# A change to a kernel

A Trainium2 kernel in raw Bass for eight cores. Each change is traced through the code before it is run; then its result is given, and at the end why.

## The inputs

From the reference program:

~~~python
kernel_name = 'mk_hybrid_d1_jaxref_r8_c9af60'
~~~

The reference program's inputs, by name, type and shape, before any split over the cores:

~~~text
L0_attn_a_hidden_states: float32 [8, 256, 128]
L0_attn_a_in_proj_w: float32 [512, 128]
L0_attn_a_conv_w: float32 [256, 1, 4]
L0_attn_a_conv_b: float32 [256]
L0_attn_a_A_log: float32 [4]
L0_attn_a_dt_w: float32 [4, 256]
L0_attn_a_dt_b: float32 [4]
L0_attn_a_B_w: float32 [256, 256]
L0_attn_a_C_w: float32 [256, 256]
L0_attn_a_D: float32 [4]
L0_attn_a_ln_w: float32 [256]
L0_attn_a_ln_b: float32 [256]
L0_attn_a_out_proj_w: float32 [128, 256]
L0_attn_b_W_DQ: float32 [64, 8]
L0_attn_b_W_UQ: float32 [8, 64]
L0_attn_b_W_DKV: float32 [128, 8]
L0_attn_b_W_UKV: float32 [16, 128]
L0_attn_b_W_QR: float32 [64, 8]
L0_attn_b_W_KR: float32 [64, 8]
L0_attn_b_W_O: float32 [8, 8]
L0_attn_b_q_norm_w: float32 [8]
L0_attn_b_k_norm_w: float32 [8]
L0_ffn_shared_w1: float32 [512, 128]
L0_ffn_shared_w2: float32 [128, 512]
L0_ffn_experts_w1: float32 [8, 512, 128]
L0_ffn_experts_w2: float32 [8, 128, 512]
L0_ffn_gate_w: float32 [8, 128]
~~~

## The kernel

This version passes the check below. Parts that the changes do not touch are left out, as marked.

~~~python
from contextlib import ExitStack
import numpy as np
import concourse.bass as bass
from concourse import mybir
F32 = mybir.dt.float32
F32R = mybir.dt.float32r
BF16 = mybir.dt.bfloat16
U32 = mybir.dt.uint32
I32 = mybir.dt.int32
ALU = mybir.AluOpType
ACT = mybir.ActivationFunctionType
AX = mybir.AxisListType
CORES = 8
P = 128
# ... lines 15 to 17 left out
def hybrid_kernel(nc, x, front_w, mamba_w, moe_w, latent_w, low_w, w_o_t, out):
    C, D = x.shape[1], x.shape[2]
    T = C * P
    KI, NH, TAPS = 2, 4, 4
    DI = KI * P
    HP = DI // NH
# ... lines 24 to 26 left out
    H = 16
    HD = D // H
# ... lines 29 to 31 left out
    NSEC = 4
# ... lines 33 to 37 left out
    assert C == 2 and D == P and HALF == T and NE == 8
    with ExitStack() as ctx:
        def sb(name, shape, dt=F32, stack=ctx):
            return stack.enter_context(nc.sbuf_tensor(name, shape, dt))
        def sem(name):
            return ctx.enter_context(nc.semaphore(name))
        PS = ctx.enter_context(nc.psum_tensor("PS", [P, 8, 512], F32))
        X = sb("X", [P, C, D])
# ... lines 46 to 49 left out
        xn = sb("xn", [P, C, D])
# ... lines 51 to 60 left out
        front_s = sb("front_s", [P, front_w.shape[1]])
        mamba_s = sb("mamba_s", [P, mamba_w.shape[1]])
        latent_s = sb("latent_s", [P, 3 * HD])
        low_s = sb("low_s", [64, 4 * HD])
        w_o_s = sb("w_o_s", [HD, HD])
# ... lines 66 to 69 left out
        w_in_s = field(front_s, 2 * DI)
        conv_w_s = field(front_s, KI * TAPS).rearrange("p (k t) -> p k t", k=KI)
        conv_b_s = field(front_s, KI)
        skip_s = field(front_s, KI)
        at[0] = 0
        dt_w_s = field(mamba_s, KI * NH).rearrange("p (k h) -> p k h", k=KI)
        bc_s = field(mamba_s, 2 * KI * DI)
        w_out_s = field(mamba_s, KI * D).rearrange("p (k n) -> p k n", k=KI)
        gate_w_s = field(mamba_s, NE)
        a_log_s, dt_b_s = (field(mamba_s, NH) for _ in range(2))
        ln_ws_s, ln_bs_s = (field(mamba_s, KI) for _ in range(2))
        qn_s, kn_s = (field(mamba_s, HD) for _ in range(2))
        small = sb("small", [HD, NSEC * HD])
        av = sb("av", [HD, HD])
# ... lines 84 to 102 left out
        gates = sb("gates", [P, NE, C])
        gates_t = sb("gates_t", [C * NE, P])
        gates_d = [nc.dram_tensor(f"gates_d{m}", (C * NE, P), F32).ap() for m in range(2)]
        mamba = ExitStack()
        raw = sb("raw", [P, 1 + NE, 2, HID], stack=mamba)
        xn_t = sb("xn_t", [P, TAPS - 1 + T], stack=mamba)
        w_tap = sb("w_tap", [P, TAPS, P], stack=mamba)
        conv_o = sb("conv_o", [P, T], stack=mamba)
        xs_t = sb("xs_t", [P, KI, T], stack=mamba)
# ... lines 112 to 118 stand in the diff
        c_t = sb("c_t", [P, KI, T], stack=mamba)
        skip_d = sb("skip_d", [P, KI, P], stack=mamba)
        wo_w = sb("wo_w", [P, KI, D], stack=mamba)
        wo_b = sb("wo_b", [P, KI, D], stack=mamba)
        z_t = sb("z_t", [P, C, DI], stack=mamba)
        dec = sb("dec", [P, NH, DEC], stack=mamba)
        mix = sb("mix", [P, NH, DEC], stack=mamba)
        yst = sb("yst", [P, C, 6], stack=mamba)
        ymv = sb("ymv", [P, C, 2], stack=mamba)
        ylg = sb("ylg", [P, C], stack=mamba)
        yrs = sb("yrs", [P, C], stack=mamba)
        gated = sb("gated", [P, C, DI], stack=mamba)
        g_t = sb("g_t", [P, C, DI], stack=mamba)
        mamba.close()
# ... lines 133 to 152 left out
        s_x = sem("s_x"); s_front = sem("s_front"); s_mw = sem("s_mw"); s_aw = sem("s_aw"); s_out = sem("s_out")
# ... lines 154 to 158 left out
        s_zero = sem("s_zero"); s_xn_ps = sem("s_xn_ps"); s_xnt_a = sem("s_xnt_a"); s_xnt_d = sem("s_xnt_d")
        s_xc_ps = sem("s_xc_ps"); s_z_ps = sem("s_z_ps");
        s_tap_row = sem("s_tap_row"); s_w_tap = sem("s_w_tap"); s_tap = sem("s_tap")
        s_z = sem("s_z"); s_zt_ps = sem("s_zt_ps"); s_zt = sem("s_zt"); s_wo = sem("s_wo");
        s_skip = sem("s_skip"); s_v_ps = sem("s_v_ps")
        s_xs = sem("s_xs"); s_ea = sem("s_ea")
        s_nabs = sem("s_nabs"); s_u = sem("s_u"); s_lg = sem("s_lg")
        s_la = sem("s_la"); s_ab = sem("s_ab"); s_b_ps = sem("s_b_ps"); s_c_ps = sem("s_c_ps"); s_xr_ps = sem("s_xr_ps")
        s_bt = sem("s_bt"); s_ct = sem("s_ct"); s_xdt = sem("s_xdt")
        s_ab_ps = sem("s_ab_ps"); s_dec = sem("s_dec"); s_g_ps = sem("s_g_ps"); s_mix = sem("s_mix")
        s_y_ps = sem("s_y_ps"); s_yst = sem("s_yst"); s_ymv = sem("s_ymv"); s_ylg = sem("s_ylg"); s_yrs = sem("s_yrs")
        s_ob_ps = sem("s_ob_ps"); s_gated = sem("s_gated"); s_gt_ps = sem("s_gt_ps"); s_gt = sem("s_gt"); s_o_ps = sem("s_o_ps")
# ... lines 171 to 178 left out
        m_gated = pair("m_gated"); m_acc = pair("m_acc"); m_acc_ps = pair("m_acc_ps"); m_res = pair("m_res")
        s_aw_ps = sem("s_aw_ps"); s_small = sem("s_small"); s_qrow = sem("s_qrow"); s_small2 = sem("s_small2")
# ... lines 181 to 190 left out
        EARLY = 4
        def rows(c):
            return slice(c * P, (c + 1) * P)
        def m_banks(g):
            return (0, 6) if g == 0 else (4, 2)
        def e_banks(g):
            return (0, 6) if g < NG - 1 else (4, 2)
        def o_bank(g):
            return 7 if g < NG - 1 else 3
        def chunks(n):
            return [slice(0, 2 * T)] if n < UNITS - 1 else [slice(0, T), slice(T, 2 * T)]
        def whole(n, cols):
            return PS[:, n % RING, cols] if n < UNITS - 1 else h_last[:, cols]
        DOWN_BANKS = (4, 6, 7, 5)
# ... lines 205 to 212 stand in the diff
        picked = picks[:, 32:32 + C * NE].rearrange("p (c e) -> p c e", c=C)
        ln_rs = [PS[:, 3 - c, 511:512] for c in range(C)]
        turned = PS[:, 6:6 + C, 0:P]
        def projected(bank, n):
            return PS[:, bank:bank + n, :].rearrange("p i (c n) -> p (i c) n", c=C)[:, :, 0:NSEC * HG * HD]
        def section(b, s):
            n = HG * HD
            return projected(2 * b, 2)[:, :, s * n:(s + 1) * n].rearrange("p t (j e) -> p t j e", j=HG)
        def part(t, b):
            return t[:, TILES // 2 * b:TILES // 2 * (b + 1), :, :]
        def slots(pad, b, first, n):
            return part(pad, b)[:, :, :, first * HD:(first + n) * HD].rearrange("p t j (a e) -> p (t j) a e", a=n)
        def wide(t, b, n):
# ... lines 226 to 232 stand in the diff
            for k in range(1 + NE):
                sp.dma_start(raw[:, k, :, :], moe_w[k]).then_inc(s_raw[k], 16)
            for m in range(2):
                sp.wait_ge(m_gates_t[m], 1)
                sp.dma_start(gates_d[m], gates_t[:, :]).then_inc(m_gates_d[m], 16)
                sp.wait_ge(m_gates_d[m], 16)
                for i, (e0, e1) in enumerate(((0, 2), (2, NE))):
# ... lines 240 to 248 stand in the diff
                pool.wait_ge(s_hi_a, 2 * k + part + 1)
                pool.tensor_tensor(w_lo[:, k, part, :], raw[:, k, part, :], w_hi[:, k, part, :].bitcast(F32),
                                   ALU.subtract).then_inc(s_w_lo, 1)
            def constants():
                pool.memset(ident[:, :], 0.0).then_inc(s_const, 1)
                pool.wait_ge(s_const, 1)
                pool.affine_select(out=ident[:, 0:P], in_=ident[:, 0:P], compare_op=ALU.not_equal, fill=1.0,
                                   base=0, pattern=[[-1, P]], channel_multiplier=1).then_inc(s_ident, 1)
                pool.memset(head_of[:, :], 1.0).then_inc(s_const, 1)
                pool.wait_ge(s_ident, 1)
                pool.tensor_copy(rep8[:, :, :], ident[0:HD, 0:HD].unsqueeze(1).broadcast_to((HD, H, HD))).then_inc(s_rep, 1)
# ... lines 260 to 266 left out
                pool.tensor_tensor(head_in[:, :], head_of[:, 0:2 * HG], head_of[:, 2 * HG:H], ALU.add).then_inc(s_head_in, 1)
                pool.wait_ge(s_head_in, 1)
                pool.tensor_tensor(head_in[:, 0:HG], head_in[:, 0:HG], head_in[:, HG:2 * HG], ALU.add).then_inc(s_head_in, 1)
            def masks():
                pool.iota(iota_i[:, :], pattern=[[1, NE]], base=0, channel_multiplier=0).then_inc(s_const, 1)
                pool.wait_ge(s_const, 5)
                pool.wait_ge(s_zero, 3)
                pool.tensor_copy(iota[:, :], iota_i[:, :]).then_inc(s_const, 1)
                pool.affine_select(out=mask_ts[:, :, :], in_=mask_ts[:, :, :], compare_op=ALU.is_ge, fill=MASKED,
                                   base=0, pattern=[[0, 4], [-1, P]], channel_multiplier=1).then_inc(s_const, 1)
                pool.affine_select(out=mask_st[:, :, :], in_=mask_st[:, :, :], compare_op=ALU.is_ge, fill=MASKED,
# ... lines 278 to 284 stand in the diff
                pool.wait_ge(s_mw, 16)
                for t, by in ((wo_b, ln_bs_s), (wo_w, ln_ws_s)):
                    for k in range(KI):
                        pool.tensor_scalar(t[:, k, :], w_out_s[:, k, :], by[:, k:k + 1], None, ALU.mult).then_inc(s_wo, 1)
            def query_row():
                pool.wait_ge(s_small, 3)
                pool.tensor_tensor(small[:, 3 * HD:4 * HD], small[:, 3 * HD:4 * HD], qn_s[0:HD, :], ALU.mult).then_inc(s_qrow, 1)
            def attention_weights():
                pool.wait_ge(s_wrep, 1)
                pool.wait_ge(s_head_in, 2)
                pool.tensor_tensor(w_all[:, :, :, :], wa_rep[:, :].rearrange("p (s e) -> p s e", s=NSEC).unsqueeze(2)
                                   .broadcast_to((P, NSEC, HG, HD)),
                                   head_in[:, 0:HG].unsqueeze(1).unsqueeze(3).broadcast_to((P, NSEC, HG, HD)),
                                   ALU.mult).then_inc(s_wall, 1)
# ... lines 299 to 307 left out
            def late_keys():
                pool.wait_ge(s_pads, 6)
                pool.wait_ge(s_kt, 1)
                for j in range(HG):
                    lanes = slice(SLOT * j, SLOT * (j + 1))
# ... lines 313 to 315 left out
                for c, at_ in enumerate((0, T)):
                    pool.wait_ge(s_exp, 2 * g + c + 1)
                    pool.affine_select(out=probs[:, g % 3, :, at_:at_ + P], in_=probs[:, g % 3, :, at_:at_ + P],
                                       compare_op=ALU.is_ge, fill=0.0, base=0, pattern=pairs,
                                       channel_multiplier=-1).then_inc(s_seen, 1)
            constants()
            mamba_weights()
            masks()
            output_weights()
# ... lines 325 to 331 stand in the diff
            attention_pads()
            late_keys()
            pool.wait_ge(s_kz_p, HG)
            for g in range(NG - 1):
                hide_future(g)
        @block.scalar
        def _(act):
            def both_logs():
                act.preload_act_table_set("natural_log_exp_and_others")
            def ln_root(n):
                for c in range(C):
                    act.wait_ge(s_mv, C * n + c + 1)
                    act.activation(ln_lg[:, c:c + 1], ln_mv[:, c, 1:2], ACT.Ln, bias=LN_EPS).then_inc(s_ln_lg, 1)
                    act.wait_ge(s_ln_lg, C * n + c + 1)
                    act.activation(ln_rs[c], ln_lg[:, c:c + 1], ACT.Exp, scale=-0.5).then_inc(s_rs, 1)
            def round_high(k, part):
# ... lines 348 to 360 stand in the diff
                act.activation(xs_t[:, 1, :], conv_o[:, :], ACT.Silu).then_inc(s_xs, 1)
                act.wait_ge(s_z_ps, 1)
                act.activation(z_act[:, :, :], PS[:, 4, :].rearrange("p (c n) -> p c n", c=C), ACT.Silu).then_inc(s_z, 1)
                both_logs()
                act.wait_ge(s_nabs, 1)
                act.activation(u[:, :, :], nabs[:, :, :], ACT.Exp).then_inc(s_u, 1)
                act.wait_ge(s_u, 1)
                act.activation(lg[:, :, :], u[:, :, :], ACT.Ln, bias=1.0).then_inc(s_lg, 1)
                act.wait_ge(s_mw, 16)
                act.activation(ea[:, :], a_log_s, ACT.Exp).then_inc(s_ea, 1)
                act.wait_ge(s_la, 1)
                act.activation(AB[:, :, :], la[:, :, :], ACT.Exp, scale=-1.0).then_inc(s_ab, 1)
# ... lines 373 to 393 stand in the diff
                    act.wait_ge(s_ylg, c + 1)
                    act.activation(yrs[:, c:c + 1], ylg[:, c:c + 1], ACT.Exp, scale=-0.5).then_inc(s_yrs, 1)
# ... lines 396 to 401 stand in the diff
                act.copy(wa_rep[:, :], PS[:, 7, 0:NSEC * HD]).then_inc(s_wrep, 1)
                ln_root(1)
                act.preload_act_table(ACT.Silu)
            def moe_act(m):
                if m == 1:
                    ln_root(3)
                    act.preload_act_table(ACT.Silu)
                def hidden(n):
                    act.wait_ge(m_up[m], n + 1)
# ... lines 411 to 417 left out
                act.copy(xt[:, :].rearrange("p (c t) -> p c t", c=C), turned).then_inc(m_xt[m], 1)
# ... lines 419 to 422 left out
                for n in range(2, UNITS):
                    hidden(n)
                    if m == 0 and n in range(3, 3 + 2 * (NE - EARLY)):
                        round_high(EARLY + 1 + (n - 3) // 2, (n - 3) % 2)
            def attn_act():
                both_logs()
                ln_root(2)
                for c in range(C):
                    act.wait_ge(s_xa_ps, c + 1)
                    act.copy(xa_t[:, rows(c)], turned[:, c, :]).then_inc(s_xat, 1)
# ... lines 433 to 442 left out
                def key_high(b):
                    act.wait_ge(s_k2, b + 1)
                    act.copy(slots(k_pad, b, 0, 2).bitcast(F32R), wide(k2, b, 2)).then_inc(s_khi, 1)
                def query_high(b):
                    act.wait_ge(s_q1, b + 1)
                    act.copy(slots(q_pad, b, 0, 3)[:, :, 0:3:2, :].bitcast(F32R), wide(q1, b, 2)).then_inc(s_qhi, 1)
                def value_columns(b):
                    act.wait_ge(s_k2, b + 1)
                    act.copy(part(v_pad, b)[:, :, :, 0:HD], section(b, 2)).then_inc(s_v, 1)
                def turned_keys(g):
                    act.wait_ge(s_kt_ps, 1)
                    for j in range(HG // 2):
                        lanes = slice(SLOT * j, SLOT * (j + 1))
                        act.copy(k_z[lanes, g, j, :], PS[lanes, 4, g * T:(g + 1) * T]).then_inc(s_kz_a, 1)
                def turned_queries(g):
                    act.wait_ge(s_qt_ps, 1)
                    act.copy(q_t[:, 0, g, :], PS[:, 7, g * T:(g + 1) * T]).then_inc(s_qt, 1)
                def queries_out(g):
                    act.wait_ge(s_q2_ps, g + 1)
                    act.copy(q_t[:, 1, g, :], PS[:, 3, 0:T]).then_inc(s_q2, 1)
                def values_out(g):
                    act.wait_ge(s_pv, g + 1)
                    act.copy(o_t[:, g, :], PS[:, o_bank(g), 0:T]).then_inc(s_ot, 1)
# ... lines 466 to 483 left out
                act.copy(k_t[:, :, :], PS[:, 5, :].rearrange("p (g t) -> p g t", g=2)).then_inc(s_kt, 1)
                act.wait_ge(s_qt_ps, 2)
                act.copy(q_t[:, 0, 2:NG, :], PS[:, 3, :].rearrange("p (g t) -> p g t", g=2)).then_inc(s_qt, 1)
                act.wait_ge(s_kt, 1)
                for j in range(HG):
                    lanes = slice(SLOT * j, SLOT * (j + 1))
                    act.copy(k_z[lanes, 2, j, :], k_t[lanes, 0, :]).then_inc(s_kz_a, 1)
# ... lines 491 to 498 left out
                    act.wait_ge(s_e_ps, 2 * g + 1)
                    act.activation(probs[:, g % 3, :, 0:T], PS[:, wide_:wide_ + 2, :].rearrange("p k (j t) -> p (k j) t", j=2),
                                   ACT.Exp).then_inc(s_exp, 1)
                    act.wait_ge(s_e_ps, 2 * g + 2)
                    act.activation(probs[:, g % 3, :, T:DEC], PS[:, narrow, :].rearrange("p (j t) -> p j t", j=HG),
                                   ACT.Exp).then_inc(s_exp, 1)
                values_out(NG - 1)
            mamba_act()
# ... lines 507 to 512 stand in the diff
            def keep_clock(n, bank):
                for _ in range(n):
# ... lines 515 to 526 stand in the diff
                keep_clock(1, 7)
# ... lines 528 to 536 stand in the diff
                    first = TAPS - 1 + c * P
                    mm = pe.matmul(PS[:, 4, c * DI:(c + 1) * DI], xn_t[:, first:first + P], w_in_s[:, DI:2 * DI],
                                   start=True, stop=True)
                mm.then_inc(s_z_ps, 1)
                def rows_of_x(k):
# ... lines 542 to 557 stand in the diff
                    return pe.matmul(PS[:, bank, place * T:(place + 1) * T], bc_s[:, first:first + P], xs_t[:, k, :],
                                     start=k == 0 and place == 0, stop=k == KI - 1 and (place == 1 or bank > 0))
                def turned_decays(half):
                    for h in (2 * half, 2 * half + 1):
                        for c in range(C):
                            at_ = (h % 2) * T + c * P
# ... lines 564 to 579 stand in the diff
                lanes = [slice(HP * i, HP * (i + 1)) for i in range(2)]
                for k in range(KI):
                    pe.wait_ge(s_ct, k + 1)
                    for i in range(2):
                        pe.matmul(PS[:, 4 + 2 * k + i, 0:T], b_t[lanes[i], k, 0:P], c_t[lanes[i], k, :], start=True, stop=True)
                    for i in range(2):
                        pe.matmul(PS[:, 4 + 2 * k + i, T:DEC], b_t[lanes[i], k, P:T], c_t[lanes[i], k, P:T],
                                  start=True, stop=True).then_inc(s_g_ps, 1)
                pe.wait_ge(s_skip, KI)
# ... lines 589 to 601 stand in the diff
                    own = slice(h * HP, (h + 1) * HP)
                    m0 = pe.matmul(PS[:, 0, own], mix[:, h, 0:P], xdt[:, 0, own], start=False, stop=last)
                    if last:
                        m0.then_inc(s_y_ps, 1)
                    pe.matmul(PS[:, 1, own], mix[:, h, P:T], xdt[:, 0, own], start=False, stop=False)
                    m1 = pe.matmul(PS[:, 1, own], mix[:, h, T:DEC], xdt[:, 1, own], start=False, stop=last)
                m1.then_inc(s_y_ps, 1)
                for c in range(C):
# ... lines 610 to 623 stand in the diff
                for c in range(C):
                    pe.wait_ge(s_gated, c + 1)
                    for k in range(KI):
# ... lines 627 to 632 stand in the diff
                    for k in range(KI):
                        mm = pe.matmul(PS[:, 5 + c, 0:D], g_t[:, c, k * P:(k + 1) * P], wo_w[:, k, :],
                                       start=k == 0, stop=k == KI - 1)
                    mm.then_inc(s_o_ps, 1)
                pe.wait_ge(s_small2, 1)
                pe.wait_ge(s_qrow, 1)
# ... lines 639 to 645 stand in the diff
                        pe.wait_ge(s_wrep, 1)
                    for c in range(C):
                        pe.wait_ge(s_xn, C * (1 + 2 * m) + c + 1)
                        pe.transpose(turned[:, c, :], xn[:, c, :], eye).then_inc(m_xt_ps, 1)
                def up_weights(n, i):
                    e, h = n // 2, n % 2
                    return (w[:, e, 0, (2 * h + i) * P:(2 * h + i + 1) * P] for w in (w_hi, w_lo))
                def up_from_high(n, i):
                    o, (hi, lo) = PS[:, n % RING, i * T:(i + 1) * T], up_weights(n, i)
# ... lines 655 to 687 left out
                def logits_of_rows():
                    pe.wait_ge(m_xt[m], 1)
                    for c in range(C):
                        mm = pe.matmul(PS[:, 7, c * NE:(c + 1) * NE], xt[:, rows(c)], gate_w_s, start=True, stop=True)
# ... lines 692 to 716 left out
                for c in range(C):
                    pe.matmul(PS[:, 6 + c, 0:P], acc[:, rows(c)], eye, start=True, stop=False)
                for c in range(C):
                    pe.wait_ge(m_gated[m], NE + c + 1)
                    pe.matmul(PS[:, 6 + c, 0:P], gy[:, NE % 2, rows(c)], eye, start=False, stop=True).then_inc(m_acc_ps[m], 1)
            def attn_pe():
                keep_clock(9, 0)
# ... lines 724 to 727 left out
                for half in range(2):
                    for c in range(C):
                        pe.wait_ge(s_xat, c + 1)
                        for i in (2 * half, 2 * half + 1):
                            strip = slice(i * SLOT, (i + 1) * SLOT)
                            mm = pe.matmul(PS[:, i, c * 2 * P:c * 2 * P + NSEC * HG * HD], xa_t[strip, rows(c)],
                                           w_all[strip, :, :, :].rearrange("p s j e -> p (s j e)"), start=True, stop=True)
                    mm.then_inc(s_qkvm_ps, 1)
                keep_clock(11, 5)
# ... lines 737 to 768 left out
                def second_maxima(g):
                    wide = m_banks(g)[0]
                    for b in range(2):
                        both = PS[:, wide + b, :].rearrange("p (j t) -> p j t", j=2)
                        for c in range(C):
                            mm = pe.matmul(both[:, :, rows(c)], q_t[:, 0, g, P:T], k_z[:, g, 2 * b:2 * b + 2, rows(c)],
# ... lines 775 to 810 left out
                def values(g):
                    if 0 < g < NG - 1:
                        pe.wait_ge(s_ot, g)
                    for c in range(C):
# ... lines 815 to 818 left out
                        for j in range(HG):
                            strip = slice(SLOT * j, SLOT * (j + 1))
# ... lines 821 to 836 left out
                keep_clock(3, 5)
# ... lines 838 to 866 left out
                for half in range(2):
                    for i in range(2):
# ... lines 869 to 873 left out
                        for c in range(C):
                            mm = pe.transpose(PS[:, 4 * half + c, i * P:(i + 1) * P], o_t[:, g, rows(c)], eye)
                    mm.then_inc(s_or, 1)
                keep_clock(12, 6)
# ... lines 878 to 881 left out
        @block.vector
        def _(dve):
            def tile_stats(n, c):
                dve.bn_stats(ln_st[:, c, :], X[:, c, :]).then_inc(s_stats, 1)
                dve.wait_ge(s_stats, C * n + c + 1)
                dve.bn_aggr(ln_mv[:, c, :], ln_st[:, c, :]).then_inc(s_mv, 1)
            def normalise(n):
                for c in range(C):
                    dve.wait_ge(s_rs, C * n + c + 1)
# ... lines 891 to 897 stand in the diff
                for delay in range(1, TAPS):
                    dve.wait_ge(s_tap, delay)
                    dve.scalar_tensor_tensor(conv_o[:, delay:T], PS[:, 3, 0:T - delay],
                                             conv_w_s[:, 1, TAPS - 1 - delay:TAPS - delay], conv_o[:, delay:T],
# ... lines 902 to 907 stand in the diff
                dve.wait_ge(s_u, 1)
                dve.tensor_scalar(w, u[:, :, :], 1.0, None, ALU.add)
                dve.drain()
                dve.scalar_tensor_tensor(e_w, w, -1.0, u[:, :, :], ALU.add, ALU.subtract)
                dve.drain()
                dve.tensor_tensor(r_w, vp[:, :, :], e_w, ALU.subtract)
                dve.wait_ge(s_lg, 1)
                dve.drain()
                dve.tensor_tensor(DT, lg[:, :, :], r_w, ALU.add)
                dve.wait_ge(s_ea, 1)
                dve.drain()
                dve.tensor_tensor(la[:, :, :], DT, ea[:, :].unsqueeze(1).broadcast_to((P, C, NH)), ALU.mult).then_inc(s_la, 1)
                dve.tensor_copy(DT_s[:, :, :], DT)
                dve.drain()
                dve.wait_ge(s_xr_ps, 1)
                dve.tensor_tensor(heads(xdt[:, :, :]), heads(x_rows),
                                  DT_s[:, :, :].unsqueeze(3).broadcast_to((P, C, NH, HP)), ALU.mult).then_inc(s_xdt, 1)
            def heads(t):
                return t.rearrange("p c (h e) -> p c h e", h=NH)
            def decays():
                def decay(h):
                    dve.wait_ge(s_ab_ps, h // 2 + 1)
                    a = PS[:, 2 + h // 2, (h % 2) * T:(h % 2 + 1) * T]
                    dve.tensor_tensor_scan(dec[:, h, 0:T], a, ident[:, :], 0.0, ALU.mult, ALU.add)
                    dve.tensor_tensor_scan(dec[:, h, T:DEC], a[:, P:T], ident[:, 0:P], 0.0, ALU.mult, ALU.add).then_inc(s_dec, 1)
                def weigh(h):
# ... lines 934 to 944 stand in the diff
                    dve.bn_stats(yst[:, c, :], PS[:, c, 0:DI]).then_inc(s_yst, 1)
                for c in range(C):
                    dve.wait_ge(s_yst, c + 1)
                    dve.bn_aggr(ymv[:, c, :], yst[:, c, :]).then_inc(s_ymv, 1)
                for c in range(C):
                    dve.wait_ge(s_ymv, c + 1)
                    dve.scalar_tensor_tensor(gated[:, c, :], PS[:, c, 0:DI], ymv[:, c, 0:1], z_act[:, c, :],
                                             ALU.subtract, ALU.mult).then_inc(s_gated, 1)
            def mamba_dve():
                dve.memset(still[:, :], 0.0).then_inc(s_zero, 1)
# ... lines 955 to 971 stand in the diff
                                         kn_s.unsqueeze(1).broadcast_to((P, HG, HD)), ALU.mult, ALU.mult).then_inc(s_rowk, 1)
                step_sizes()
                decays()
                gate_rows()
                dve.wait_ge(s_ob_ps, C)
                dve.tensor_tensor(X[:, :, :], X[:, :, :], PS[:, 4, 0:C * D].rearrange("p (c n) -> p c n", c=C),
                                  ALU.add).then_inc(s_x1, 1)
                dve.wait_ge(s_yrs, C)
                dve.wait_ge(s_x1, 1)
                for c in range(C):
                    dve.wait_ge(s_o_ps, c + 1)
                    dve.scalar_tensor_tensor(X[:, c, :], PS[:, 5 + c, 0:D], yrs[:, c:c + 1], X[:, c, :],
                                             ALU.mult, ALU.add).then_inc(s_x1, 1)
# ... lines 985 to 987 left out
            def moe_dve(m):
                normalise(1 + 2 * m)
                for c in range(C):
                    dve.wait_ge(m_xt_ps, C * m + c + 1)
                    dve.tensor_copy(XH[:, rows(c)], turned[:, c, :]).then_inc(m_xh[m], 1)
# ... lines 993 to 995 left out
                def low(n):
# ... lines 997 to 1000 left out
                def best():
# ... lines 1002 to 1006 left out
                    dve.drain()
                    dve.tensor_copy(top_s, top[:, :, 0:2])
                    dve.drain()
# ... lines 1010 to 1012 left out
                def pick_experts():
                    dve.drain()
                    dve.tensor_copy(top_if, top_i[:, :, 0:2])
                    dve.wait_ge(s_const, 9)
                    dve.drain()
                    for i in range(2):
                        dve.tensor_tensor(pick[:, i, :, :], iota[:, :].unsqueeze(1).broadcast_to((P, C, NE)),
                                          top_if[:, :, i:i + 1].broadcast_to((P, C, NE)), ALU.is_equal)
                def gate_rows():
                    dve.wait_ge(m_th[m], 1)
                    for i in range(2):
                        dve.tensor_scalar(top_p[:, i, :], th[:, :], 0.5 - i, 0.5, ALU.mult, ALU.add)
                    dve.drain()
                    for i in range(2):
                        dve.tensor_tensor((pick[:, 0, :, :], picked)[i], pick[:, i, :, :],
                                          top_p[:, i, :].unsqueeze(2).broadcast_to((P, C, NE)), ALU.mult)
                    dve.drain()
                    dve.tensor_tensor(gates[:, :, :].rearrange("p e c -> p c e"), pick[:, 0, :, :], picked,
                                      ALU.add).then_inc(m_gates[m], 1)
                def gate(e):
                    dve.wait_ge(m_down[m], 2 * (e + 1))
                    o = PS[:, down_bank(e), 0:T]
                    if e == 0:
                        dve.tensor_copy(acc[:, :], o).then_inc(m_acc[m], 1)
                        dve.drain().then_inc(m_gated[m], 1)
# ... lines 1038 to 1042 left out
                    dve.tensor_tensor(gy[:, e % 2, :], gates_b[:, e - 1, :], o, ALU.mult).then_inc(m_gated[m], 1)
                def add(e):
                    dve.wait_ge(m_gated[m], e + 1)
                    dve.wait_ge(m_acc[m], e)
                    dve.tensor_tensor(acc[:, :], acc[:, :], gy[:, e % 2, :], ALU.add).then_inc(m_acc[m], 1)
                low(0)
                best()
                low(1)
                pick_experts()
                low(2)
                gate_rows()
                low(3)
# ... lines 1055 to 1057 left out
                for n in range(4, UNITS):
# ... lines 1059 to 1062 left out
                    low(n)
                    if n in expert_at:
                        add(expert_at[n])
                gate(NE - 1)
                add(NE - 1)
                dve.wait_ge(m_down[m], UNITS)
                for c in range(C):
                    dve.tensor_tensor(gy[:, NE % 2, rows(c)], gates_b[:, NE - 1, rows(c)], PS[:, down_bank(NE), rows(c)],
                                      ALU.mult).then_inc(m_gated[m], 1)
                for c in range(C):
                    dve.wait_ge(m_acc_ps[m], c + 1)
                    dve.tensor_tensor(X[:, c, :], X[:, c, :], PS[:, 6 + c, 0:P], ALU.add).then_inc(m_res[m], 1)
                if m == 0:
                    for c in range(C):
                        dve.wait_ge(m_res[m], c + 1)
                        tile_stats(2, c)
            def attn_dve():
                normalise(2)
                dve.wait_ge(s_rowk, 1)
                def weigh_keys(b):
                    dve.wait_ge(s_sq, b + 1)
                    dve.tensor_tensor(part(kw, b), section(b, 1), row_k[:, :, :].unsqueeze(1).broadcast_to((P, 4, HG, HD)),
                                      ALU.mult).then_inc(s_kw, 1)
                def mean_squares(b):
                    dve.wait_ge(s_sq, b + 1)
                    dve.tensor_reduce(part(ss, b).rearrange("p t s j -> p (t s j)"),
                                      sq[:, 4 * b:4 * b + 4, :].rearrange("p t (n e) -> p (t n) e", e=HD),
                                      AX.X, ALU.add).then_inc(s_ss, 1)
                def roots(b, s):
                    return part(ss, b)[:, :, s, :].unsqueeze(3).broadcast_to((P, TILES // 2, HG, HD))
                def keys(b):
                    dve.wait_ge(s_kw, b + 1)
                    dve.wait_ge(s_rr, b + 1)
                    dve.tensor_tensor(part(k1, b), part(kw, b), roots(b, 1), ALU.mult)
                    dve.tensor_tensor(part(q1, b), section(b, 0), roots(b, 0), ALU.mult).then_inc(s_q1, 1)
                def rotated(b):
                    dve.drain()
                    dve.tensor_tensor(part(k2, b), part(k1, b), section(b, 3), ALU.add).then_inc(s_k2, 1)
# ... lines 1101 to 1108 left out
                def turned_keys(g):
                    dve.wait_ge(s_kt_ps, 1)
                    for j in range(HG // 2, HG):
                        lanes = slice(SLOT * j, SLOT * (j + 1))
# ... lines 1113 to 1128 left out
                for g in range(NG):
                    wide_, narrow = m_banks(g)
                    dve.wait_ge(s_m_ps, 2 * g + 1)
                    dve.tensor_reduce(neg_max[:, g, 0, :], PS[:, narrow, :].rearrange("p (j t) -> p j t", j=HG), AX.X, ALU.max,
                                      negate=True).then_inc(s_max, 1)
                    dve.wait_ge(s_m_ps, 2 * g + 2)
                    dve.tensor_reduce(neg_max[:, g, 1, :], PS[:, wide_:wide_ + 2, :].rearrange("p k (j t) -> p (k j) t", j=2),
                                      AX.X, ALU.max, negate=True).then_inc(s_max, 1)
# ... lines 1137 to 1150 left out
                def divided(half):
                    dve.wait_ge(s_div, 2 * half + 1)
                    dve.tensor_tensor(o_r[:, half], row_values(half)[:, :, :, 0:HD],
                                      den[:, half].unsqueeze(3).broadcast_to((P, C, H // 2, HD)), ALU.mult).then_inc(s_div, 1)
                def added(half):
                    dve.wait_ge(s_div, 2 * half + 2)
                    own = X[:, :, half * H // 2 * HD:(half + 1) * H // 2 * HD]
                    dve.tensor_tensor(own, own, o_r[:, half].rearrange("p c h e -> p c (h e)"), ALU.add).then_inc(s_ox, 1)
# ... lines 1159 to 1171 left out
def kernel(**inputs):
# ... lines 1173 to 1184 left out
    shared = dict(
        front_w=np.concatenate([a["in_proj_w"].T, on_partitions(a["conv_w"].reshape(-1, a["conv_w"].shape[-1])),
                                on_partitions(a["conv_b"].reshape(-1, 1)),
                                on_partitions(np.repeat(a["D"], a["in_proj_w"].shape[0] // 2 // len(a["D"])).reshape(-1, 1))], axis=1),
# ... lines 1189 to 1201 left out
    args = [nc.dram_tensor(k, in_maps[0][k].shape, F32, kind="ExternalInput").ap()
            for k in ("x", "front_w", "mamba_w", "moe_w", "latent_w", "low_w", "w_o_t")]
# ... lines 1204 to 1207 left out
~~~

## The check

Each version is built for the chip and then run in the instruction-level simulator with its race detector on. The run must end, and the outputs must be finite and agree with the reference within bounds. A version can fail by a data race, a semaphore race, a deadlock, NaN or inf, wrong values, a read of memory that it has not written, or a refusal by the build. The simulator fills memory that was never written with NaN and refuses most reads of bytes that still belong to an earlier tile.

## Change 1, to the kernel above

~~~diff
--- before.py
+++ after.py
@@ -112,7 +112,6 @@
         z_act = sb("z_act", [P, C, DI], stack=mamba)
         xdt = sb("xdt", [P, C, DI], stack=mamba)
         ea = sb("ea", [P, NH], stack=mamba)
-        ones = sb("ones", [1, P], stack=mamba)
         nabs, vp, u, lg, DT_s, la, AB = (sb(f"dt_{n}", [P, C, NH], stack=mamba)
                                          for n in ("nabs", "vp", "u", "lg", "DT", "la", "AB"))
         b_t = sb("b_t", [P, KI, T], stack=mamba)
@@ -205,8 +204,8 @@
         def down_bank(e):
             return DOWN_BANKS[e % len(DOWN_BANKS)]
         x_rows = PS[:, 5:5 + C, 0:KI * P]
-        v, w, e_w, r_w, DT = (PS[:, 3, T + C * NH * i:T + C * NH * (i + 1)].rearrange("p (c h) -> p c h", c=C)
-                              for i in range(5))
+        v, w, e_w, r_w, DT, v_raw = (PS[:, 3, T + C * NH * i:T + C * NH * (i + 1)].rearrange("p (c h) -> p c h", c=C)
+                                     for i in range(6))
         tap_rows = PS[:, 4, :].rearrange("p (t n) -> p t n", t=TAPS)
         picks = PS[:, 5, 384:512]
         top_s, top_if, top_p = (picks[:, 4 * i:4 * (i + 1)].rearrange("p (a b) -> p a b", a=2) for i in range(3))
@@ -226,7 +225,8 @@
             return part(t, b).rearrange("p t j e -> p (t j) e").unsqueeze(2).broadcast_to((P, TILES // 2 * HG, n, HD))
         @block.sync
         def _(sp):
-            sp.dma_start(X[:, :, :], x).then_inc(s_x, 16)
+            sp.dma_start(X[0:P // 2, :, :], x[0:P // 2]).then_inc(s_x, 16)
+            sp.dma_start(front_s[0:P // 2, :], front_w[0:P // 2]).then_inc(s_front, 16)
             sp.dma_start(mamba_s[:, :], mamba_w).then_inc(s_mw, 16)
             for dst, src in ((latent_s, latent_w), (low_s, low_w), (w_o_s, w_o_t)):
                 sp.dma_start(dst[:, :], src).then_inc(s_aw, 16)
@@ -240,9 +240,9 @@
                     sp.dma_start(gates_b[:, e0:e1, :].rearrange("p e t -> p (e t)"),
                                  gates_d[m][C * e0:C * e1, :].rearrange("(o j) p -> o (j p)", o=1)
                                  .broadcast_to((P, (e1 - e0) * T))).then_inc(m_gb[i][m], 16)
-            sp.wait_ge(m_res[1], C)
-            sp.dma_start(out[:, :, :], X[:, :, :]).then_inc(s_out, 16)
-            sp.wait_ge(s_out, 16)
+            sp.wait_ge(m_res[1], 1)
+            sp.dma_start(out[:, 0, :], X[:, 0, :]).then_inc(s_out, 16)
+            sp.wait_ge(s_out, 16 * C)
         @block.gpsimd
         def _(pool):
             def take_low(k, part):
@@ -278,7 +278,7 @@
                                    base=0, pattern=[[0, 4], [1, P]], channel_multiplier=-1).then_inc(s_const, 1)
                 pool.tensor_copy(ident_b[:, :], ident[:, 0:P]).then_inc(s_const, 1)
             def mamba_weights():
-                pool.wait_ge(s_front, 16)
+                pool.wait_ge(s_front, 2 * 16)
                 for k in range(KI):
                     pool.tensor_scalar(skip_d[:, k, :], ident[:, 0:P], skip_s[:, k:k + 1], None, ALU.mult).then_inc(s_skip, 1)
             def output_weights():
@@ -325,7 +325,7 @@
             for k in range(1 + NE):
                 for part in range(2):
                     take_low(k, part)
-                if k == 2:
+                if k == 3:
                     query_row()
                 if k == NE - 1:
                     attention_weights()
@@ -348,13 +348,14 @@
                 act.wait_ge(s_raw[k], 16)
                 act.copy(w_hi[:, k, part, :], raw[:, k, part, :]).then_inc(s_hi_a, 1)
             def mamba_act():
-                act.dma_start(front_s[:, :], front_w).then_inc(s_front, 16)
+                act.dma_start(X[P // 2:P, :, :], x[P // 2:P]).then_inc(s_x, 16)
+                act.dma_start(front_s[P // 2:P, :], front_w[P // 2:P]).then_inc(s_front, 16)
                 both_logs()
                 ln_root(0)
                 act.wait_ge(s_xn_ps, 1)
                 act.copy(xn_t[:, TAPS - 1:TAPS - 1 + P], PS[:, 0, 0:P]).then_inc(s_xnt_a, 1)
                 act.preload_act_table(ACT.Silu)
-                act.wait_ge(s_front, 16)
+                act.wait_ge(s_front, 2 * 16)
                 act.wait_ge(s_xc_ps, 2)
                 act.activation(xs_t[:, 0, :], PS[:, 2, 0:T], ACT.Silu, bias=conv_b_s[:, 0:1]).then_inc(s_xs, 1)
                 act.wait_ge(s_tap, TAPS)
@@ -373,21 +374,19 @@
                 act.wait_ge(s_b_ps, 1)
                 act.copy(b_t[:, :, :], PS[:, 0, :].rearrange("p (q t) -> p q t", q=KI)).then_inc(s_bt, 1)
                 for k in range(KI):
+                    round_high(0, k)
                     act.wait_ge(s_c_ps, k + 1)
                     act.copy(c_t[:, k, :], PS[:, (1, 7)[k], 0:T]).then_inc(s_ct, 1)
-                for k in range(EARLY):
+                for k in range(1, EARLY):
                     for part in range(2):
                         round_high(k, part)
-                    if k == 2:
-                        act.wait_ge(s_aw_ps, 1)
-                        act.copy(small[:, 0:2 * HD], PS[0:HD, 2, 0:2 * HD]).then_inc(s_small, 1)
-                        act.mul(small[:, 3 * HD:4 * HD], PS[0:HD, 2, 3 * HD:4 * HD], HD ** -0.5).then_inc(s_small, 1)
-                        act.copy(av[:, :], PS[0:HD, 2, 4 * HD:5 * HD]).then_inc(s_small, 1)
                 for c in range(C):
                     act.wait_ge(s_zt_ps, c + 1)
                     act.copy(z_t[:, c, :], PS[:, 5 + c, 0:DI]).then_inc(s_zt, 1)
-                act.wait_ge(s_aw_ps, 2)
-                act.copy(small[:, 2 * HD:3 * HD], PS[0:HD, 7, 0:HD]).then_inc(s_small2, 1)
+                act.wait_ge(s_aw_ps, 1)
+                act.copy(av[:, :], PS[0:HD, 7, 4 * HD:5 * HD]).then_inc(s_small, 1)
+                act.mul(small[:, 3 * HD:4 * HD], PS[0:HD, 7, 3 * HD:4 * HD], HD ** -0.5).then_inc(s_small, 1)
+                act.copy(small[:, 0:2 * HD], PS[0:HD, 7, 0:2 * HD]).then_inc(s_small, 1)
                 for c in range(C):
                     act.wait_ge(s_ymv, c + 1)
                     act.activation(ylg[:, c:c + 1], ymv[:, c, 1:2], ACT.Ln, bias=LN_EPS).then_inc(s_ylg, 1)
@@ -396,6 +395,8 @@
                 for c in range(C):
                     act.wait_ge(s_gt_ps, c + 1)
                     act.copy(g_t[:, c, :], PS[:, 2 + c, 0:DI]).then_inc(s_gt, 1)
+                act.wait_ge(s_aw_ps, 2)
+                act.copy(small[:, 2 * HD:3 * HD], PS[0:HD, 4, C * D:C * D + HD]).then_inc(s_small2, 1)
                 for part in range(2):
                     round_high(EARLY, part)
                 act.wait_ge(s_aw_ps, 3)
@@ -507,6 +508,8 @@
             moe_act(0)
             attn_act()
             moe_act(1)
+            act.wait_ge(m_res[1], C)
+            act.dma_start(out[:, 1, :], X[:, 1, :]).then_inc(s_out, 16)
         @block.tensor
         def _(pe):
             eye = ident[:, 0:P]
@@ -515,12 +518,13 @@
                     pe.matmul(PS[:, bank, :], still[:, 0:P], still[:, :], start=True, stop=True)
             def mamba_pe():
                 pe.wait_ge(s_zero, 1)
-                keep_clock(7, 7)
+                keep_clock(9, 7)
                 pe.wait_ge(s_ident, 1)
-                pe.wait_ge(s_front, 16)
+                pe.wait_ge(s_front, 2 * 16)
                 for t in range(TAPS):
                     mm = pe.transpose(tap_rows[:, t, :], conv_w_s[:, 0, t:t + 1].broadcast_to((P, P)), eye)
                 mm.then_inc(s_tap_row, 1)
+                keep_clock(2, 7)
                 for c in range(C):
                     pe.wait_ge(s_xn, c + 1)
                     pe.transpose(PS[:, c, 0:P], xn[:, c, :], eye).then_inc(s_xn_ps, 1)
@@ -528,9 +532,9 @@
                 pe.wait_ge(s_xnt_a, 1)
                 pe.wait_ge(s_xnt_d, 1)
                 pe.matmul(PS[:, 3, 0:T], w_in_s[:, P:2 * P], xn_t[:, TAPS - 1:], start=True, stop=True).then_inc(s_xc_ps, 1)
-                pe.wait_ge(s_w_tap, 1)
                 pe.wait_ge(s_zero, 4)
                 for t in range(TAPS):
+                    pe.wait_ge(s_w_tap, t // (TAPS // 2) + 1)
                     mm = pe.matmul(PS[:, 2, 0:T], w_tap[:, t, :], xn_t[:, t:t + T], start=t == 0, stop=t == TAPS - 1)
                 mm.then_inc(s_xc_ps, 1)
                 for c in range(C):
@@ -542,16 +546,14 @@
                     for c in range(C):
                         mm = pe.transpose(x_rows[:, c, k * P:(k + 1) * P], xs_t[:, k, rows(c)], eye)
                     return mm
-                pe.wait_ge(s_xs, 1)
+                pe.wait_ge(s_mw, 16)
+                pe.wait_ge(s_xs, 2)
+                for c in range(C):
+                    for k in range(KI):
+                        mm = pe.matmul(v_raw[:, c, :], xs_t[:, k, rows(c)], dt_w_s[:, k, :], start=c == 0 and k == 0,
+                                       stop=c == C - 1 and k == KI - 1)
+                mm.then_inc(s_v_ps, 1)
                 rows_of_x(0)
-                pe.wait_ge(s_mw, 16)
-                pe.wait_ge(s_zero, 5)
-                pe.wait_ge(s_xs, 2)
-                for c in range(C):
-                    for k in range(KI):
-                        pe.matmul(v[:, c, :], xs_t[:, k, rows(c)], dt_w_s[:, k, :], start=c == 0 and k == 0, stop=False)
-                    mm = pe.matmul(v[:, c, :], ones[0:1, :], dt_b_s[0:1, :], start=False, stop=c == C - 1)
-                mm.then_inc(s_v_ps, 1)
                 rows_of_x(1).then_inc(s_xr_ps, 1)
                 def project(bank, weights, n, place, k):
                     first = (weights * KI + k) * DI + n * P
@@ -564,16 +566,16 @@
                             mm = pe.transpose(PS[:, 2 + half, at_:at_ + P], AB[:, c, h:h + 1].broadcast_to((P, P)), eye)
                     mm.then_inc(s_ab_ps, 1)
                 project(0, 0, 0, 0, 0)
+                project(0, 0, 0, 0, 1)
                 project(0, 0, 1, 1, 0)
-                project(1, 1, 0, 0, 0)
-                project(7, 1, 1, 0, 0)
+                project(0, 0, 1, 1, 1).then_inc(s_b_ps, 1)
                 pe.wait_ge(s_ab, 1)
                 turned_decays(0)
-                project(0, 0, 0, 0, 1)
-                project(0, 0, 1, 1, 1).then_inc(s_b_ps, 1)
+                project(1, 1, 0, 0, 0)
+                project(1, 1, 0, 0, 1).then_inc(s_c_ps, 1)
                 pe.wait_ge(s_xdt, 1)
                 turned_decays(1)
-                project(1, 1, 0, 0, 1).then_inc(s_c_ps, 1)
+                project(7, 1, 1, 0, 0)
                 project(7, 1, 1, 0, 1).then_inc(s_c_ps, 1)
                 pe.wait_ge(s_z, 1)
                 pe.wait_ge(s_bt, 1)
@@ -589,13 +591,13 @@
                 for c in range(C):
                     for k in range(KI):
                         pe.matmul(PS[:, c, k * P:(k + 1) * P], xs_t[:, k, rows(c)], skip_d[:, k, :], start=k == 0, stop=False)
-                pe.wait_ge(s_aw, 16 * 3)
-                pe.wait_ge(s_dec, 2)
-                low = [low_s[:, i * HD:(i + 1) * HD] for i in range(4)]
-                dkv, uk, uv = (latent_s[:, i * HD:(i + 1) * HD] for i in range(3))
-                for i, a, b in ((0, low[0], low[1]), (1, dkv, uk), (3, low[3], low[2]), (4, uv, dkv)):
-                    mm = pe.matmul(PS[0:HD, 2, i * HD:(i + 1) * HD], a, b, start=True, stop=True)
-                mm.then_inc(s_aw_ps, 1)
+                def attention_products():
+                    pe.wait_ge(s_aw, 16 * 3)
+                    low = [low_s[:, i * HD:(i + 1) * HD] for i in range(4)]
+                    dkv, uk, uv = (latent_s[:, i * HD:(i + 1) * HD] for i in range(3))
+                    for i, a, b in ((0, low[0], low[1]), (1, dkv, uk), (3, low[3], low[2]), (4, uv, dkv)):
+                        mm = pe.matmul(PS[0:HD, 7, i * HD:(i + 1) * HD], a, b, start=True, stop=True)
+                    mm.then_inc(s_aw_ps, 1)
                 for h in range(NH):
                     pe.wait_ge(s_mix, h + 1)
                     last = h == NH - 1
@@ -610,14 +612,13 @@
                     for k in range(KI):
                         mm = pe.transpose(PS[:, 5 + c, k * P:(k + 1) * P], z_act[:, c, k * P:(k + 1) * P], eye)
                     mm.then_inc(s_zt_ps, 1)
+                attention_products()
                 def norm_biases(c):
                     pe.wait_ge(s_zt, c + 1)
                     for k in range(KI):
                         mm = pe.matmul(PS[:, 4, c * D:(c + 1) * D], z_t[:, c, k * P:(k + 1) * P], wo_b[:, k, :],
                                        start=k == 0, stop=k == KI - 1)
                     mm.then_inc(s_ob_ps, 1)
-                pe.wait_ge(s_small, 3)
-                pe.matmul(PS[0:HD, 7, 0:HD], av[:, :], w_o_s[:, :], start=True, stop=True).then_inc(s_aw_ps, 1)
                 keep_clock(2, 3)
                 pe.wait_ge(s_wo, KI)
                 norm_biases(0)
@@ -627,6 +628,8 @@
                         mm = pe.transpose(PS[:, 2 + c, k * P:(k + 1) * P], gated[:, c, k * P:(k + 1) * P], eye)
                     mm.then_inc(s_gt_ps, 1)
                 norm_biases(1)
+                pe.wait_ge(s_small, 3)
+                pe.matmul(PS[0:HD, 4, C * D:C * D + HD], av[:, :], w_o_s[:, :], start=True, stop=True).then_inc(s_aw_ps, 1)
                 pe.wait_ge(s_wo, 2 * KI)
                 for c in range(C):
                     pe.wait_ge(s_gt, c + 1)
@@ -639,7 +642,7 @@
                 pe.wait_ge(s_rep, 1)
                 pe.matmul(PS[:, 7, 0:NSEC * HD], rep8[:, :, :].rearrange("e h f -> e (h f)"), small[:, :],
                           start=True, stop=True).then_inc(s_aw_ps, 1)
-                keep_clock(7, 1)
+                keep_clock(6, 1)
             def moe_pe(m):
                 def turn_rows():
                     if m == 0:
@@ -891,7 +894,6 @@
                     dve.scalar_tensor_tensor(xn[:, c, :], X[:, c, :], ln_mv[:, c, 0:1], ln_rs[c].broadcast_to((P, D)),
                                              ALU.subtract, ALU.mult).then_inc(s_xn, 1)
             def convolution():
-                dve.wait_ge(s_front, 16)
                 dve.wait_ge(s_xc_ps, 1)
                 dve.tensor_scalar(conv_o[:, :], PS[:, 3, 0:T], conv_w_s[:, 1, TAPS - 1:TAPS], conv_b_s[:, 1:2],
                                   ALU.mult, ALU.add).then_inc(s_tap, 1)
@@ -902,6 +904,8 @@
                                              ALU.mult, ALU.add).then_inc(s_tap, 1)
             def step_sizes():
                 dve.wait_ge(s_v_ps, 1)
+                dve.tensor_tensor(v, v_raw, dt_b_s.unsqueeze(1).broadcast_to((P, C, NH)), ALU.add)
+                dve.drain()
                 dve.tensor_scalar(vp[:, :, :], v, 0.0, None, ALU.max)
                 dve.drain()
                 dve.scalar_tensor_tensor(nabs[:, :, :], vp[:, :, :], -2.0, v, ALU.mult, ALU.add).then_inc(s_nabs, 1)
@@ -934,11 +938,12 @@
                     dve.wait_ge(s_dec, h + 1)
                     dve.wait_ge(s_g_ps, h + 1)
                     dve.tensor_tensor(mix[:, h, :], dec[:, h, :], PS[:, 4 + h, 0:DEC], ALU.mult).then_inc(s_mix, 1)
-                decay(0)
+                for h in range(NH - 1):
+                    decay(h)
+                weigh(0)
+                decay(NH - 1)
                 for h in range(1, NH):
-                    decay(h)
-                    weigh(h - 1)
-                weigh(NH - 1)
+                    weigh(h)
             def gate_rows():
                 for c in range(C):
                     dve.wait_ge(s_y_ps, c + 1)
@@ -955,17 +960,20 @@
                 dve.memset(mask_ts[:, :, :], 0.0).then_inc(s_zero, 1)
                 dve.memset(mask_st[:, :, :], 0.0).then_inc(s_zero, 1)
                 dve.memset(xn_t[:, 0:TAPS - 1], 0.0).then_inc(s_zero, 1)
-                dve.memset(ones[:, :], 1.0).then_inc(s_zero, 1)
-                dve.wait_ge(s_x, 16)
+                dve.wait_ge(s_x, 2 * 16)
                 for c in range(C):
                     tile_stats(0, c)
                 normalise(0)
-                dve.wait_ge(s_front, 16)
+                def tap_weights(first):
+                    own = slice(first, first + TAPS // 2)
+                    dve.tensor_tensor(w_tap[:, own, :], w_in_s[:, 0:P].unsqueeze(1).broadcast_to((P, TAPS // 2, P)),
+                                      tap_rows[:, own, :], ALU.mult).then_inc(s_w_tap, 1)
+                dve.wait_ge(s_front, 2 * 16)
                 dve.wait_ge(s_tap_row, 1)
-                dve.tensor_tensor(w_tap[:, :, :], w_in_s[:, 0:P].unsqueeze(1).broadcast_to((P, TAPS, P)), tap_rows,
-                                  ALU.mult).then_inc(s_w_tap, 1)
+                tap_weights(0)
                 dve.wait_ge(s_xn_ps, 2)
                 dve.tensor_copy(xn_t[:, TAPS - 1 + P:], PS[:, 1, 0:P]).then_inc(s_xnt_d, 1)
+                tap_weights(TAPS // 2)
                 convolution()
                 dve.wait_ge(s_mw, 16)
                 dve.scalar_tensor_tensor(row_k[:, :, :], qn_s.unsqueeze(1).broadcast_to((P, HG, HD)), HD ** -0.5,
~~~

### Trace

1. Hunks in order.
 - `ones` is dropped, and `v_raw` is added at bank 3, columns 296 to 304.
 - The loads of X and `front_s` are split by partition halves over the SP and ACT queues. `s_x` and `s_front` now reach 32.
 - The store is split by c over SP and ACT. `s_out` now reaches 32.
 - Pool waits for `s_front` at 32, and `query_row` moves from k==2 to k==3.
 - ACT: `round_high(0, k)` goes between the C copies. The `small`/`av` copies now read bank 7, after `z_t`. The `s_small2` copy reads bank 4, columns 256 to 264, after `g_t`.
 - PE: more clock matmuls; `s_w_tap` is waited on in two steps; `v_raw` matmuls come without the bias; `project` is reordered; `attention_products` moves to bank 7; the `av` product moves to bank 4 after `norm_biases(1)`.
 - DVE: the wait in `convolution` is removed, the bias add becomes a DVE op, the `decay`/`weigh` order changes, and `w_tap` is built in two halves.

2. Split loads: could one half satisfy the wait? Each DMA adds 16, and `dve.wait_ge(s_x, 2 * 16)` needs all 32, so both must be complete. Printed readers of `front_s` on Pool, ACT and PE wait for 32. On DVE the removed wait in `convolution` is preceded by `dve.wait_ge(s_front, 2 * 16)` on the same queue.

3. Split store: SP needs `m_res[1]` at 1 and stores c=0; ACT needs 2 and stores c=1. The increments come from DVE ops in c order, and each names its own half of X. SP's last wait is 32. Both halves are covered.

4. Removal of `ones`: `s_zero` now ends at 4 (still, two masks, xn_t). The printed waits ask for 1, 3 and 4, and the wait for 5 is gone with its reader. Nothing printed hangs on it.

5. Taps: `tap_weights(0)` reads bank 4 and adds 1 to `s_w_tap`; then comes the xn_t copy, and `tap_weights(2)` adds the second. PE runs t=0,1 after 1 and t=2,3 after 2. The `z` projection into bank 4 follows the wait for 2, so both reads of `tap_rows` have ended. The two clock matmuls use bank 7, which nobody else uses then. PE issues `tap_row` before the `xn` transposes, so no cycle arises.

6. `v_raw`: PE waits `s_xs` 2, which follows all four `s_tap` increments, so DVE has finished reading bank 3. (c0,k0) starts and clears the bank's bits, (c0,k1) adds, (c1,k0) overwrites columns with clear bits, and (c1,k1) adds. DVE then adds `dt_b_s`: one PSUM input, one SBUF input, shape (P,2,4), with a drain after it. All partitions of `dt_b_s` are now read; the host lines that fill them are left out. `a_log_s`, cut beside it, is already read on all partitions. `turned_decays(1)`, which overwrites bank 3, still waits for `s_xdt`, after DT's last read.

7. `project`: in bank 0 the order is place 0 k0 (start), place 0 k1, place 1 k0 (clear bits, overwrite), place 1 k1. Banks 1 and 7 start and finish as pairs, giving `s_c_ps` 1 then 2, and ACT copies bank 1 then 7. Accumulation is right in each.

8. Could the rounds deadlock? `s_hi_a` keeps the order (0,0),(0,1),(1,0)... up to 8. Pool reaches `query_row` after `take_low(3, 1)` and waits for `s_small` 3. ACT raises it after `s_aw_ps` 1, which PE raises after `s_zt_ps`, needing `s_mix` 4 and `s_skip`. Pool gave `s_skip` and `s_wo` earlier, so the chain ends.

9. Decays: the DVE order is decay 0,1,2, weigh 0, decay 3, weigh 1,2,3. decay(2) needs `s_ab_ps` 2, whose `s_xdt` DVE has already given. The counts of `s_dec` and `s_mix` stay ordered by h.

10. Bank 7 for `attention_products`: G for h=3 sits in bank 7 and is read by weigh(3). PE has passed `pe.wait_ge(s_mix, h + 1)` at h=3, i.e. 4, before the products. ACT's read of C there was closed by `s_ct` 2. The removed `s_dec` wait guarded bank 2, which is no longer the target. The later replication into bank 7 waits for `s_small2`, which ACT gives after its three bank 7 reads.

11. Bank 4 for the `av` product. Question: who else uses bank 4 at that time? PE runs `norm_biases(1)`, whose last matmul takes `s_ob_ps` to 2, and next `pe.wait_ge(s_small, 3)` and `pe.matmul(PS[0:HD, 4, C * D:C * D + HD], ...)`, columns 256 to 264 on partitions 0 to 7. DVE meanwhile sits at `dve.wait_ge(s_ob_ps, C)` and then reads `PS[:, 4, 0:C * D]`, columns 0 to 256 on all partitions. The bytes are disjoint, but the bank and quadrant 0 are the same.

12. Does `s_small` 3 order the two? ACT raises it after `s_aw_ps` 1, before the `s_ymv` work; it does not depend on the DVE add into X. By then PE has also passed both `s_gated` waits, so `s_small` is very likely already 3. The matmul follows `norm_biases(1)` directly, just as `s_ob_ps` releases DVE. DVE gives `s_x1` after its read, but PE does not wait for it here. The accesses are unordered and overlap on the natural schedule.

13. The Trainium skill's PSUM page states that two engines in one bank and quadrant at once collide, even at disjoint columns, reads against reads included. So ACT's copy of `PS[0:HD, 4, C * D:C * D + HD]` into `small`, waiting only for `s_aw_ps` 2 and its own queue, is also unordered with the DVE read. The surrounding code does separate such pairs: `value_columns` waits for `s_k2` although it merely reads another section of the same banks.

14. Other new bank uses: `keep_clock(2, 3)` writes bank 3 after all `s_dec` reads; the `gated` transposes go to banks 2 and 3, free of readers by then. No further pair appears.

15. Weighing: the loads, waits, accumulation and semaphore order hold. The `av` product in bank 4 has no edge to DVE's residual read of that bank, and the timing puts them together. The forecast is a PSUM bank conflict, with a pass possible only if the detector ignores disjoint columns.

Verdict before the run: it fails with a data race (chance of passing: 17 in 100).

### Result

The version failed with a data race.

~~~text
PsumBankConflict: PSUM bank conflict (core 0): DVE READ(PS) and the earlier PE WRITE(PS) both use PSUM bank 4, partitions 0-31, and nothing orders them: the earlier instruction is PE instruction #92 and engine DVE is only synchronized with PE instructions through #91.
Prior Instruction I-691 :  PE Matmult wait:S[s_small]>=3 out=[dt.float32@PS_set+2304:[[4096, 8], [1, 8]]] in=[dt.float32@w_o_s_set:[[8, 8], [1, 8]], dt.float32@av_set:[[8, 8], [1, 8]]] start_tensor_calc=True stop_tensor_calc=True tile_size=(32, 32) tile_position=(0, 0)  update:S[s_aw_ps]++1
Current Instruction I-1638 : DVE TensorTensor wait:S[s_ob_ps]>=2 out=[dt.float32@X_set:[[256, 128], [1, 256]]] in=[dt.float32@X_set:[[256, 128], [1, 256]], dt.float32@PS_set+2048:[[4096, 128], [1, 256]]] op=AluOpType.add  update:S[s_x1]++1
~~~

## Trying a fix

Steps 11 to 13 found this fault: I-691 is the `av` product at bank 4, I-1638 the DVE residual add, and ACT's copy is equally unordered. Bank 7 needs no new edge: `s_small` 3 closes its reads, and replication already waits for `s_small2`; waiting for `s_x1` would work too.

~~~diff
--- before.py
+++ after.py
@@ -397,5 +397,5 @@
                     act.copy(g_t[:, c, :], PS[:, 2 + c, 0:DI]).then_inc(s_gt, 1)
                 act.wait_ge(s_aw_ps, 2)
-                act.copy(small[:, 2 * HD:3 * HD], PS[0:HD, 4, C * D:C * D + HD]).then_inc(s_small2, 1)
+                act.copy(small[:, 2 * HD:3 * HD], PS[0:HD, 7, 0:HD]).then_inc(s_small2, 1)
                 for part in range(2):
                     round_high(EARLY, part)
@@ -630,5 +630,5 @@
                 norm_biases(1)
                 pe.wait_ge(s_small, 3)
-                pe.matmul(PS[0:HD, 4, C * D:C * D + HD], av[:, :], w_o_s[:, :], start=True, stop=True).then_inc(s_aw_ps, 1)
+                pe.matmul(PS[0:HD, 7, 0:HD], av[:, :], w_o_s[:, :], start=True, stop=True).then_inc(s_aw_ps, 1)
                 pe.wait_ge(s_wo, 2 * KI)
                 for c in range(C):
~~~

Both accesses leave bank 4. In bank 7 the product overwrites columns 0 to 8 only after ACT has made its three earlier reads, and the final replication waits for the copy. Counts and queue order stay as they were, so no cycle is added. The remaining risk is a second fault behind the first, above all the left-out host fill of `dt_b_s`, now read on every partition; the printed bank uses look ordered. Chance of passing: 87 in 100.

The patched version passed the check.

The pass confirms that moving the `av` product and ACT's copy to bank 7 clears the conflict; the patched version was not run on a chip. The patch cures the fault and adds no wait. It gives up only the bank 4 placement. The cause credits `s_small` 3 with closing bank 7's reads: that holds for ACT's three, while DVE's `weigh(3)` read is closed by `s_mix` 4. ACT's copy was not tested apart from the matmul.

## Why change 1 failed

The rule that decides the case is the Trainium skill's PSUM page, as step 13 gives it: two engines in one bank and quadrant need an order, even at disjoint columns. The page measured a TensorE write against a VectorE read raising an error and returning wrong data, so on a chip the read can come back wrong when the two overlap in time. Before the change this product went to bank 7, ahead of `norm_biases`.

The trace in hindsight. Steps 11 and 12 decided it: they found the wait that releases DVE just as PE goes on to the `av` matmul, with none joining the two. One slip stands in step 14: it lists `keep_clock(2, 3)` and the `gated` transposes among new bank uses, but both are unchanged lines of the diff; its finding that they are safe holds. Step 13's second fault, ACT's copy from bank 4 against the same DVE read, is unordered by the printed waits; the run stopped on the PE pair, so that pair was not reported. The patched version lacks it, since its copy reads bank 7. The result also settles step 15's doubt: this detector counts disjoint columns of one bank. Step 6 left open the host lines that fill `dt_b_s`; the patched version keeps that add and passed the check. Step 13's reading of why `value_columns` waits for `s_k2` is an inference.

To carry over. When a small product is moved into spare columns of a PSUM bank, list every other engine's access to that bank and quadrant at that time, and find a wait that orders each one, however far apart the columns are.
